# A change to a kernel

A Trainium2 kernel in Tile. Each change is traced through the code before it is run; then its result is given, and at the end why.

## The inputs

From the reference program:

~~~python
kernel_name = 'mk_decoder_preln_d2_seqx_r4_3b2358'
~~~

The reference program's inputs, by name, type and shape:

~~~text
x: float32 [16, 112, 512]
ctx_2048: float32 [16, 375, 512]
mask_BxSx4224_bf0: bool [16, 112, 1056]
L0_attn_weight_qkv: float32 [768, 512]
L0_attn_weight_proj: float32 [512, 512]
L0_xattn_ln_w: float32 [512]
L0_xattn_ln_b: float32 [512]
L0_xattn_wq: float32 [2048, 512]
L0_xattn_wq_scale: float32 []
L0_xattn_q_in_scale: float32 [512]
L0_xattn_wqx: float32 [2048, 512]
L0_xattn_wqx_scale: float32 []
L0_xattn_qx_in_scale: float32 [512]
L0_xattn_wk: float32 [1024, 512]
L0_xattn_wk_scale: float32 []
L0_xattn_k_in_scale: float32 [512]
L0_xattn_wv: float32 [1024, 512]
L0_xattn_wv_scale: float32 []
L0_xattn_v_in_scale: float32 [512]
L0_xattn_w_kv_x: float32 [2048, 512]
L0_xattn_qln_w: float32 [128]
L0_xattn_qln_b: float32 [128]
L0_xattn_kln_w: float32 [128]
L0_xattn_kln_b: float32 [128]
L0_xattn_qxln_w: float32 [128]
L0_xattn_qxln_b: float32 [128]
L0_xattn_kxln_w: float32 [128]
L0_xattn_kxln_b: float32 [128]
L0_xattn_wproj: float32 [512, 4096]
L0_xattn_proj_w_scale: float32 []
L0_xattn_proj_in_scale: float32 []
L0_xattn_proj_smooth: float32 [4096]
L0_ffn_gate_w: float32 [512, 8]
L0_ffn_w1: float32 [8, 512, 448]
L0_ffn_w2: float32 [8, 448, 512]
L0_ffn_w3: float32 [8, 512, 448]
L0_ffn_sw1: float32 [512, 448]
L0_ffn_sw2: float32 [448, 512]
L0_ffn_sw3: float32 [512, 448]
L0_ffn_expert_bias: float32 [8]
L1_attn_Wq: float32 [512, 512]
L1_attn_bq: float32 [512]
L1_attn_Wk: float32 [512, 512]
L1_attn_bk: float32 [512]
L1_attn_Wv: float32 [512, 512]
L1_attn_bv: float32 [512]
L1_attn_Wo: float32 [512, 512]
L1_attn_bo: float32 [512]
L1_xattn_wq: float32 [512, 512]
L1_xattn_wk: float32 [512, 512]
L1_xattn_wv: float32 [512, 512]
L1_xattn_wo: float32 [512, 512]
L1_ffn_W_up: float32 [2048, 512]
L1_ffn_W_gate: float32 [2048, 512]
L1_ffn_W_down: float32 [512, 2048]
~~~

## The kernel

This version passes the check below. Parts that the changes do not touch are left out, as marked.

~~~python
import math
from contextlib import ExitStack
import concourse.bass as bass
import concourse.tile as tile
from concourse import mybir
# ... lines 6 to 11 stand in the diff
AF = mybir.ActivationFunctionType
ALU = mybir.AluOpType
AX = mybir.AxisListType
PSUM = bass.MemoryType.PSUM
DRAM = bass.MemoryType.DRAM
P = 128
B, S, D = 16, 112, 512
SC = 375
CC = 125
NCH = 3
KC = D // P
GB = 4
NB = B // GB
NT = GB * S
E, HID = 8, 448
HC = 112
MW = 2 * KC * HID + 4 * D
MT = (2 * B * S + E * (P - 1)) // P
FQ = 4
SLOTS, SLOT = 4, 6144
NEG = -1.0e30
EPS = 1e-5
ROUND = 1.5 * 2.0**23
FP8_MAX = 448.0
V_LNW, V_LNB, V_INS, V_QLN, V_KLN, V_QXLN, V_KXLN, V_SMOOTH, V_BQ, V_BK, V_END = (
    0, 4, 8, 24, 26, 28, 30, 32, 64, 68, 72,
)
S_WQ, S_WK, S_WV, S_WQX, S_PIN, S_PW, S_END = 0, 1, 2, 3, 4, 5, 6
def bc(ap, shape):
    return ap.to_broadcast(shape)
class Ctx:
    pass
def chunks(slot, at, c, n, rows=P):
    return slot[:rows, at : at + c * n].rearrange("p (c n) -> p c n", c=c)
def row_stats(k, rows, t):
    nc, n = k.nc, len(rows)
    st = k.small.tile([t, n, 6], F32, tag="bn_st", name="bn_st")
    mv = k.small.tile([t, n, 2], F32, tag="bn_mv", name="bn_mv")
    rs = k.small.tile([t, n], F32, tag="bn_rs", name="bn_rs")
    for i, r in enumerate(rows):
        nc.vector.bn_stats(st[:, i, :], r)
        nc.vector.bn_aggr(mv[:, i, :], st[:, i, :])
    nc.scalar.activation(rs, mv[:, :, 1], AF.Sqrt, bias=k.eps[:t])
    nc.vector.reciprocal(rs, rs)
    return mv, rs
def normalize(k, dst, src, mv, rs, i):
    k.nc.vector.tensor_scalar(
        dst, src, mv[:, i, 0:1], rs[:, i : i + 1], ALU.subtract, ALU.mult
    )
def transposed(k, src, t):
    ps = k.psum.tile([P, KC, t], F32, tag="tr", name="ps_xt", bufs=2)
    for c in range(KC):
        k.nc.tensor.transpose(ps[:, c, :], src[:, c * P : (c + 1) * P], k.ident[:t, :t])
    return ps
def block_xt(k, wk, rows, t):
    nc = k.nc
    xt = wk.tile([P, KC, len(rows) * t], F32, tag="xt", name="xt", bufs=2)
    mv, rs = row_stats(k, rows, t)
    for i, r in enumerate(rows):
        xn = wk.tile([t, D], F32, tag="xn", name="xn", bufs=2)
        normalize(k, xn, r, mv, rs, i)
        nc.scalar.copy(xt[:, :, i * t : (i + 1) * t], transposed(k, xn, t))
    return xt
def softmax_rows(k, wk, ps, t, n, kk, scale, mask):
    nc = k.nc
    sc = wk.tile([t, n, kk], F32, tag="sm_s", name="sm_s", bufs=3)
    mx = k.small.tile([t, n], F32, tag="sm_m", name="sm_m")
    sm = k.small.tile([t, n], F32, tag="sm_d", name="sm_d")
    if mask is not None:
        nc.vector.scalar_tensor_tensor(
            sc, ps, scale, bc(mask.unsqueeze(1), [t, n, kk]), ALU.mult, ALU.add
        )
        src, scale = sc, 1.0
    else:
        src = ps
    nc.vector.tensor_reduce(mx, src, AX.X, ALU.max)
    nc.vector.tensor_tensor(sc, src, bc(mx.unsqueeze(2), [t, n, kk]), ALU.subtract)
    nc.scalar.activation(sc, sc, AF.Exp, scale=scale)
    nc.vector.tensor_reduce(sm, sc, AX.X, ALU.add)
    nc.vector.reciprocal(sm, sm)
    nc.gpsimd.tensor_tensor(sc, sc, bc(sm.unsqueeze(2), [t, n, kk]), ALU.mult)
    return sc
def narrow_heads(k, wk, xt, t, ng, qw, q_evac, kw, k_evac, v_of, scale, mask):
    nc, n = k.nc, ng * t
    at = wk.tile([P, KC, GB * t], F32, tag="at", name="at", bufs=2)
    for g in range(KC):
        qp = k.psum.tile([P, 512], F32, tag="mm", name="ps_q", bufs=3)
# ... lines 99 to 102 left out
        qt = wk.tile([P, GB * t], F32, tag="qt", name="qt", bufs=2)
        q_evac(qt[:, :n], qp[:, :n], g)
        kp = k.psum.tile([P, 512], F32, tag="mm", name="ps_k", bufs=3)
# ... lines 106 to 118 left out
            ps = k.psum.tile([t, 4, t], F32, tag="sc", name="ps_s", bufs=2)
            nc.tensor.matmul(ps, qt[:, tok], kd[:, :, tok], start=True, stop=True)
            pr = softmax_rows(k, wk, ps, t, 4, t, scale, mask)
            pt = k.psum.tile([t, 4, t], F32, tag="tr", name="ps_pt", bufs=2)
            for j in range(4):
                nc.tensor.transpose(pt[:, j, :], pr[:, j, :], k.ident[:t, :t])
            ptt = wk.tile([t, 4, t], F32, tag="ptt", name="ptt", bufs=2)
            nc.scalar.copy(ptt, pt)
            av = k.psum.tile([P, t], F32, tag="acc", name="ps_av", bufs=1)
# ... lines 128 to 134 left out
def out_rows(k, at, w, i, t, nk=KC):
    po = k.psum.tile([t, D], F32, tag="mm", name="ps_o", bufs=3)
# ... lines 137 to 147 left out
def stage_attn0(k):
    nc, slot = k.nc, k.slots["attn0", 0]
    wq = chunks(slot, 0, KC, 512)
    wkk = chunks(slot, 2048, KC, 128)
    wv = chunks(slot, 2560, KC, 128)
    wo = chunks(slot, 3072, KC, 512)
    with k.tc.tile_pool(name="s1", bufs=1) as wk:
# ... lines 155 to 171 left out
        rows = [k.x_rows[:, i, :] for i in range(total)]
        for i, row in enumerate(rows):
            nc.scalar.dma_start(out=row, in_=k.a["x_sb"][i * P : (i + 1) * P, :])
        for t0 in range(0, total, GB):
# ... lines 176 to 179 left out
                pv = k.psum.tile([P, P], F32, tag="mm", name="ps_v", bufs=3)
# ... lines 181 to 193 left out
            for i in range(ng):
                po = out_rows(k, at, wo, i, P)
                row = rows[t0 + i]
                nc.vector.tensor_tensor(row, row, po, ALU.add)
# ... lines 198 to 204 stand in the diff
        k.nc.sync.dma_start(out=k.x[:, b, :], in_=rows[b])
def to_fp8(k, y, m, t):
    nc = k.nc
    nc.vector.tensor_scalar(y, y, FP8_MAX, -FP8_MAX, ALU.min, ALU.max)
    nc.vector.tensor_scalar(m.bitcast(U16), y.bitcast(U16), 0x7F80, None, ALU.bitwise_and)
    nc.vector.tensor_scalar(m, m, 2.0**-6, 1.5 * 2.0**20, ALU.max, ALU.mult)
    nc.vector.tensor_tensor(t, y, m, ALU.add)
    nc.vector.tensor_tensor(t, t, m, ALU.subtract)
def head_norm(k, wk, x, t, n):
    nc = k.nc
    mean = k.small.tile([t, n], F32, tag=f"hn_m{n}", name="hn_m")
    var = k.small.tile([t, n], F32, tag=f"hn_v{n}", name="hn_v")
    sq = wk.tile([t, n, P], F32, tag="sq", name="sq", bufs=1)
    nc.vector.tensor_reduce(mean, x, AX.X, ALU.add)
    nc.vector.tensor_scalar(mean, mean, 1.0 / P, None, ALU.mult)
    nc.vector.tensor_tensor(x, x, bc(mean.unsqueeze(2), [t, n, P]), ALU.subtract)
    nc.scalar.activation(sq, x, AF.Square)
    nc.vector.tensor_reduce(var, sq, AX.X, ALU.add)
    nc.scalar.activation(var, var, AF.Sqrt, bias=k.eps[:t], scale=1.0 / P)
    nc.vector.reciprocal(var, var)
    nc.gpsimd.tensor_tensor(x, x, bc(var.unsqueeze(2), [t, n, P]), ALU.mult)
def scaled_shift(k, dst, src, at):
    k.nc.scalar.activation(
        dst, src, AF.Identity, bias=k.vec[:, at + 1 : at + 2], scale=k.vec[:, at : at + 1]
    )
def project_heads(k, wk, av, acc, wp, h0, first, last):
    nc = k.nc
    y = wk.tile([P, 4, S], BF16, tag="cat_y", name="cat_y", bufs=2)
    m = wk.tile([P, 4, S], BF16, tag="cat_m", name="cat_m", bufs=2)
    t = wk.tile([P, 4, S], F32, tag="cat_t", name="cat_t", bufs=2)
    nc.vector.tensor_tensor(
        y, av, bc(k.r_smooth[:, h0 : h0 + 4].unsqueeze(2), [P, 4, S]), ALU.mult
    )
    to_fp8(k, y, m, t)
    for h in range(4):
        nc.tensor.matmul(
            acc, t[:, h, :], wp[:, h, :], start=first and h == 0, stop=last and h == 3
        )
def add_scaled(k, b, acc):
# ... lines 244 to 331 stand in the diff
    nc.vector.tensor_reduce(mx, src, AX.X, ALU.max)
    nc.vector.tensor_scalar(mx, mx, -scale, None, ALU.mult)
    nc.scalar.activation(dst, src, AF.Exp, bias=mx, scale=scale, accum_out=sums)
def stage_fp8_cross(k):
    nc = k.nc
    slots = [k.slots["cross", q] for q in range(4)]
    scale = 1.0 / math.sqrt(P)
    with k.tc.tile_pool(name="s2b", bufs=1) as wk:
        for b in range(B):
            xq = wk.tile([P, KC, S], F32, tag="xq", name="xq", bufs=2)
# ... lines 342 to 344 left out
            acc = k.psum.tile([S, D], F32, tag="acc", name="ps_acc", bufs=1)
# ... lines 346 to 352 left out
                pq = k.psum.tile([S, 512], F32, tag="mm", name="ps_q", bufs=3)
# ... lines 354 to 360 left out
                    pkv = k.psum.tile([CC, 4, P], F32, tag="mm", name="ps_kv", bufs=3)
# ... lines 362 to 370 left out
                qt = wk.tile([P, 4, S], F32, tag="qt", name="qt", bufs=2)
                ps = k.psum.tile([P, 4, S], F32, tag="tr", name="ps_t", bufs=2)
# ... lines 373 to 375 left out
                kt = wk.tile([P, 2, SC], F32, tag="kt", name="kt", bufs=2)
                for g in range(2):
                    ps = k.psum.tile([P, NCH, CC], F32, tag="tr", name="ps_t", bufs=2)
# ... lines 379 to 386 left out
                    ps = k.psum.tile([S, SC], F32, tag="sc", name="ps_s", bufs=2)
                    nc.tensor.matmul(ps, qt[:, h, :], kt[:, h // 2, :], start=True, stop=True)
                    pr = wk.tile([S, SC], F32, tag="pr", name="pr", bufs=6)
# ... lines 390 to 396 left out
                ptt = wk.tile([CC, NCH, 4, S], F32, tag="ptt", name="ptt", bufs=1)
                for ch in range(NCH):
                    pt = k.psum.tile([CC, 4, S], F32, tag="tr", name="ps_pt", bufs=2)
# ... lines 400 to 404 left out
                av = k.psum.tile([P, 4, S], F32, tag="mm", name="ps_av", bufs=3)
# ... lines 406 to 420 left out
    bias = wk.tile([S, E], F32, tag="gbias", name="gbias")
    nc.sync.dma_start(out=bias, in_=k.a["gate_bias"].partition_broadcast(S))
    sh = [S, B, E]
# ... lines 424 to 431 left out
    ps = k.psum.tile(sh, F32, tag="acc", name="ps_g", bufs=1)
# ... lines 433 to 471 left out
    sh = [S, B, E]
# ... lines 473 to 481 left out
    within = k.psum.tile(sh, F32, tag="acc", name="ps_w", bufs=1)
# ... lines 483 to 485 left out
    per_b = k.psum.tile(sh, F32, tag="acc", name="ps_b", bufs=1)
    nc.tensor.matmul(per_b, ones, sel, start=True, stop=True)
    tot = new("g_tot", sh)
# ... lines 489 to 503 left out
    first = new("g_first", [S, E])
    nc.vector.tensor_tensor(first, end, nt, ALU.subtract)
    tiles = new("g_ti", [S, MT])
    nc.gpsimd.iota(
        tiles, pattern=[[1, MT]], base=0, channel_multiplier=0, allow_small_or_imprecise_dtypes=True
# ... lines 509 to 524 left out
    tab = k.psum.tile([P, 2, MT], F32, tag="acc", name="ps_tab", bufs=1)
    slots = []
# ... lines 527 to 537 left out
        slot = new(f"g_slot{i}", [S, B], I32)
        nc.vector.scalar_tensor_tensor(slot, t, float(P), pos, ALU.mult, ALU.add)
        slots.append(slot)
        what = new(f"g_what", [S, B, 2, MT])
        at = what[:, :, 0, :]
# ... lines 543 to 561 left out
    idx, weight = new("g_idx", [P, MT], I32), new("g_w", [P, MT])
# ... lines 563 to 569 left out
def moe_weights(slot):
    return (
        chunks(slot, 0, KC, HID), chunks(slot, KC * HID, KC, HID),
        chunks(slot, 2 * KC * HID, 4, D, HC),
    )
def shared_expert(k, wk, xt, g):
    nc = k.nc
    w1, w3, w2 = moe_weights(k.slots["shared", 0])
    tok = slice(g * NT, (g + 1) * NT)
    hs = []
    for f in range(4):
        cols = slice(f * HC, (f + 1) * HC)
        p1 = k.psum.tile([HC, NT], F32, tag="sc", name="ps_1", bufs=2)
        p3 = k.psum.tile([HC, NT], F32, tag="mm", name="ps_3", bufs=3)
        for pp, w in ((p1, w1), (p3, w3)):
            for c in range(KC):
                nc.tensor.matmul(pp, w[:, c, cols], xt[:, c, tok], start=c == 0, stop=c == 3)
        sl = wk.tile([P, NT], F32, tag="sl", name="sl", bufs=2)
# ... lines 588 to 591 left out
    for i in range(GB):
        b = g * GB + i
        po = k.psum.tile([S, D], F32, tag="mm", name="ps_o", bufs=3)
        for f in range(4):
            nc.tensor.matmul(
# ... lines 597 to 605 stand in the diff
    nc.scalar.copy(xt, transposed(k, xg, P))
    p1 = k.psum.tile([P, HID], F32, tag="sc", name="ps_1", bufs=2)
    p3 = k.psum.tile([P, HID], F32, tag="mm", name="ps_3", bufs=3)
    for pp, w in ((p1, w1), (p3, w3)):
        for c in range(KC):
            nc.tensor.matmul(pp, xt[:, c, :], w[:, c, :], start=c == 0, stop=c == 3)
    gate = weight[:, j : j + 1]
    sl = wk.tile([P, HID], F32, tag="sl", name="sl", bufs=2)
# ... lines 614 to 619 stand in the diff
    ht = wk.tile([HC, 4, P], F32, tag="ht", name="ht", bufs=2)
    nc.vector.tensor_copy(ht, ps)
    po = k.psum.tile([P, D], F32, tag="mm", name="ps_y", bufs=3)
# ... lines 623 to 629 stand in the diff
    with k.tc.tile_pool(name="s3", bufs=1) as wk:
        xt = wk.tile([P, KC, B * S], F32, tag="xts", name="xts")
        for g in range(NB):
            rows = [k.x[:, g * GB + i, :] for i in range(GB)]
            mv, rs = row_stats(k, rows, S)
            for i in range(GB):
                b = g * GB + i
                xn = wk.tile([P, D], F32, tag="row", name="xn", bufs=5)[:S]
# ... lines 638 to 641 left out
        idx, weight, slots, expert = routes(k, wk, hot, gate)
        for g in range(NB // 2):
            shared_expert(k, wk, xt, g)
        k.order = [n for n in range(SLOTS) if n != k.order[k.turn]]
        for j in range(MT):
            e = nc.sync.value_load(expert[:, j : j + 1], min_val=0, max_val=E - 1)
            slot = new_slot(k, "expert")
# ... lines 649 to 671 stand in the diff
        nc.gpsimd.memset(mask, 0.0)
        nc.gpsimd.affine_select(
            out=mask, in_=mask, pattern=[[-1, S]], compare_op=ALU.is_ge, fill=NEG,
            base=0, channel_multiplier=1,
        )
        rows = wk.tile([S, 2, D], F32, tag="rows", name="rows")
        nc.sync.dma_start(out=rows, in_=k.a["attn1_rows"].partition_broadcast(S))
        diagonals(k, wk, NT)
        def q_evac(dst, src, g):
            nc.vector.tensor_scalar(
                dst, src, k.vec[:, V_BQ + g : V_BQ + g + 1], root, ALU.add, ALU.mult
            )
        def k_evac(dst, src, g, j):
# ... lines 685 to 690 stand in the diff
                pv = out_rows(k, xt, wv, i, S)
                nc.vector.tensor_tensor(vn[:, i, :], pv, rows[:, 0, :], ALU.add)
            at = narrow_heads(
                k, wk, xt, S, GB,
# ... lines 695 to 699 left out
            for i in range(GB):
                b = g * GB + i
                po = out_rows(k, at, wo, i, S)
# ... lines 703 to 716 stand in the diff
            kt = wk.tile([P, KC, NT], F32, tag="kt", name="kt")
            for n, (dst, w) in enumerate(((qt, wq), (kt, wkk))):
                for f in range(KC):
                    pp = k.psum.tile([P, NT], F32, tag="mm", name="ps_p", bufs=3)
                    for c in range(KC):
                        nc.tensor.matmul(
                            pp, w[:, c, f * P : (f + 1) * P], xt[:, c, :],
# ... lines 724 to 734 stand in the diff
                nc.sync.dma_start(
                    out=cn, in_=k.a["ctx_2048"][b].rearrange("(a p) d -> p a d", p=CC)
                )
                vn = wk.tile([S, D], F32, tag="vn", name="vn", bufs=2)
                nc.scalar.copy(vn, out_rows(k, xt, wv, i, S))
                ps = k.psum.tile([S, SC + S], F32, tag="sc", name="ps_s", bufs=2)
# ... lines 741 to 748 left out
                pr = wk.tile([S, SC + S], F32, tag="pr", name="pr", bufs=2)
# ... lines 750 to 753 left out
                pt = k.psum.tile([CC, 4, S], F32, tag="tr", name="ps_pt", bufs=2)
# ... lines 755 to 759 left out
                ptt = wk.tile([CC, 4, S], F32, tag="ptt", name="ptt", bufs=2)
# ... lines 761 to 763 left out
                for f in range(KC):
# ... lines 765 to 769 left out
                    nc.tensor.matmul(
                        av[:, f, :], vn[:, cols], ptt[:S, NCH, :], start=False, stop=True
                    )
                at = wk.tile([P, KC, S], F32, tag="at", name="at", bufs=2)
# ... lines 774 to 855 stand in the diff
    at = 0
    for src in parts:
        n = src.shape[1]
        k.nc.sync.dma_start(out=slot[:, at : at + n], in_=src)
        at += n
# ... lines 861 to 871 stand in the diff
    stage_cross1, stage_ffn,
)
@with_exitstack
def program(ctx: ExitStack, tc: tile.TileContext, a, out):
# ... lines 876 to 880 left out
    k.wpool = ctx.enter_context(tc.tile_pool(name="weights", bufs=1))
    k.small = ctx.enter_context(tc.tile_pool(name="small", bufs=3))
    k.psum = ctx.enter_context(tc.tile_pool(name="psum", bufs=1, space=PSUM))
    dram = ctx.enter_context(tc.tile_pool(name="dram", bufs=1, space=DRAM))
# ... lines 885 to 890 stand in the diff
    k.eps = const.tile([P, 1], F32, tag="eps", name="eps")
    nc.gpsimd.memset(k.eps, EPS)
    k.vec = const.tile([P, V_END], F32, tag="vec", name="vec")
    nc.scalar.dma_start(out=k.vec, in_=a["vecs"])
# ... lines 895 to 897 left out
    nc.vector.reciprocal(k.r_ins, k.vec[:, V_INS : V_INS + 16])
    k.r_smooth = const.tile([P, 32], F32, tag="r_smooth", name="r_smooth")
    nc.vector.reciprocal(k.r_smooth, k.vec[:, V_SMOOTH : V_SMOOTH + 32])
    k.c_proj = const.tile([P, 1], F32, tag="c_proj", name="c_proj")
# ... lines 902 to 911 stand in the diff
    import numpy as np
    c = np.ascontiguousarray
    def kxm(w):
        n, kk = w.shape
        return w.T.reshape(kk // P, P, n).transpose(1, 0, 2)
    def pack(*parts):
        return np.concatenate([w.reshape(P, -1) for w in parts], axis=1)
# ... lines 919 to 922 left out
    def four(w, q):
        n = w.shape[0] // 4
        return w[n * q : n * (q + 1)]
# ... lines 926 to 941 left out
    got = {
# ... lines 943 to 947 left out
        "cross_w": np.stack([cross_w(q) for q in range(4)]),
        "ffn_w": np.stack([ffn_w(q) for q in range(FQ)]),
        "vecs": np.concatenate([v.reshape(-1, P).T for v in cols], axis=1),
        "scalars": np.stack([i[f"L0_xattn_{n}"].reshape(()) for n in scalars])[None],
# ... lines 952 to 960 stand in the diff
    w1, w2, w3, sw1, sw2, sw3 = (i[f"L0_ffn_{n}"] for n in ("w1", "w2", "w3", "sw1", "sw2", "sw3"))
    got["L0_ffn_gate_w"] = i["L0_ffn_gate_w"]
    got["shared_w"] = expert_w(sw1, sw3, sw2)[None]
    got["moe_w"] = np.stack([expert_w(w1[e], w3[e], w2[e]) for e in range(E)])
# ... lines 965 to 980 left out
~~~

## The check

Each version is built for the chip and then run in the instruction-level simulator with its race detector on. The run must end, and the outputs must be finite and agree with the reference within bounds. A version can fail by a data race, a semaphore race, a deadlock, NaN or inf, wrong values, a read of memory that it has not written, or a refusal by the build. The simulator fills memory that was never written with NaN and refuses most reads of bytes that still belong to an earlier tile. Tile gives a tile its slot at its first write; tiles of one tag take their slots in the order in which the code first writes them, while other ready work may be reordered; a deadlock over slots is found when the kernel is built. The race detector takes semaphore waits and drains, with what follows from them, as order. Queue order serves between TensorE's matmuls and transposes, except in the row-tile case below; on another engine it does not order a compute instruction's write after an earlier compute instruction's read, whatever the distance. It also counts as data races, when nothing orders them, two engines on one PSUM bank and 32-partition quadrant, reads included; two matmuls from different row tiles of one tiling mode into one bank and quadrant; and two Pool instructions in which different Q7 cores both read or both write the same 16 partitions, the cores being counted from each operand's start partition. A wait on an engine's compute instruction covers its earlier compute instructions. Most reads of SBUF or PSUM bytes last written under another tensor's name are refused, padding included.

## Change 1, to the kernel above

~~~diff
--- before.py
+++ after.py
@@ -6,6 +6,7 @@
 from concourse._compat import with_exitstack
 from concourse.masks import make_identity
 F32 = mybir.dt.float32
+F32R = mybir.dt.float32r
 BF16 = mybir.dt.bfloat16
 U16 = mybir.dt.uint16
 I32 = mybir.dt.int32
@@ -198,7 +199,6 @@
                 nc.sync.dma_start(
                     out=k.x_dram[(t0 + i) * P : (t0 + i + 1) * P, :], in_=row
                 )
-    load_next(k)
 def load_residual(k):
     rows = k.x_dram.rearrange("(s b) d -> b s d", b=B)
     for b in range(B):
@@ -244,88 +244,211 @@
     k.nc.vector.scalar_tensor_tensor(
         k.x[:, b, :], acc, k.c_proj[:S], k.x[:, b, :], ALU.mult, ALU.add
     )
+def rsqrt(k, dst, src, scale, bias):
+    nc, n = k.nc, src.free_size()
+    nc.gpsimd.tensor_scalar(dst, src, scale, bias, ALU.mult, ALU.add)
+    nc.gpsimd.tensor_tensor(
+        dst, dst, bc(k.minus_half[: dst.shape[0]], [dst.shape[0], n]), ALU.pow
+    )
+def round_fp8(k, wk, y, dst, scale=None):
+    nc = k.nc
+    m = wk.tile([P, 4, S], BF16, tag="r8_m", name="r8_m", bufs=2)
+    t = wk.tile([P, 4, S], F32, tag="r8_t", name="r8_t", bufs=2)
+    nc.vector.tensor_scalar(y, y, FP8_MAX, -FP8_MAX, ALU.min, ALU.max)
+    nc.vector.tensor_scalar(m.bitcast(U16), y.bitcast(U16), 0x7F80, None, ALU.bitwise_and)
+    nc.vector.tensor_scalar(m, m, 2.0**-6, 1.5 * 2.0**20, ALU.max, ALU.mult)
+    nc.vector.tensor_tensor(t, y, m, ALU.add)
+    nc.gpsimd.tensor_tensor(dst, t, m, ALU.subtract)
+class SelfWeights:
+    PARTS = ((0, 512, 0), (2048, 256, 4), (3072, 256, 8), (4096, 512, None))
+    def __init__(self, k, q, wk=None):
+        homes = (3, 0) if q % 2 else (1, 2)
+        self.hi, self.lo = (new_slot(k, "self", F32R, n) for n in homes)
+        spare = None if wk else new_slot(k, "raw", F32, 3)
+        for n in range(3):
+            if wk:
+                raw = wk.tile([P, 2048], F32, tag="raw", name="raw", bufs=2)
+            else:
+                raw = spare[:, 2048 * n : 2048 * (n + 1)]
+            k.nc.sync.dma_start(out=raw, in_=k.a["self_w"][q][:, 2048 * n : 2048 * (n + 1)])
+            for at, width, scale in self.PARTS:
+                if at // 2048 == n:
+                    self.part(k, raw[:, at % 2048 : at % 2048 + 4 * width], at, width, scale)
+    def part(self, k, raw, at, width, scale):
+        nc = k.nc
+        w = raw.rearrange("p (c n) -> p c n", c=4)
+        for c in range(4):
+            col = k.c_proj if scale is None else k.w_cols[:, scale + c : scale + c + 1]
+            nc.scalar.activation(w[:, c], w[:, c], AF.Copy, scale=col)
+        if at < 3072:
+            heads = raw.rearrange("p (h d) -> p h d", d=P)
+            n = heads.shape[1]
+            mean = k.small.tile([P, n], F32, tag="w_mean", name="w_mean")
+            nc.vector.tensor_reduce(mean, heads, AX.X, ALU.add)
+            nc.vector.tensor_scalar(mean, mean, 1.0 / P, None, ALU.mult)
+            nc.vector.tensor_tensor(heads, heads, bc(mean.unsqueeze(2), [P, n, P]), ALU.subtract)
+        for c in range(4):
+            cols = slice(at + c * width, at + (c + 1) * width)
+            nc.scalar.copy(self.hi[:, cols], w[:, c])
+            nc.gpsimd.tensor_tensor(
+                self.lo[:, cols], w[:, c], self.hi[:, cols].bitcast(F32), ALU.subtract
+            )
+    def get(self, what):
+        at, width, _ = self.PARTS[what]
+        return [chunks(w, at, 4, width) for w in (self.hi, self.lo)]
+def two_parts(k, out, lhs, w, first=True, last=True):
+    n = w[0].shape[1]
+    for c in range(n):
+        for i in range(2):
+            k.nc.tensor.matmul(
+                out, lhs(c), w[i][:, c, :], start=first and c == 0 and i == 0,
+                stop=last and c == n - 1 and i == 1,
+            )
+def quantize(k, wk, b):
+    nc = k.nc
+    x = k.x[:, b, :]
+    st = k.small.tile([S, 6], F32, tag="qz_st", name="qz_st")
+    mv = k.small.tile([S, 2], F32, tag="qz_mv", name="qz_mv")
+    rs = k.small.tile([S, 1], F32, tag="qz_rs", name="qz_rs")
+    nc.vector.bn_stats(st, x)
+    nc.vector.bn_aggr(mv, st)
+    rsqrt(k, rs, mv[:, 1:2], 1.0 + EPS, EPS * EPS)
+    xn = wk.tile([S, D], F32, tag="xn", name="xn", bufs=2)
+    nc.vector.tensor_scalar(xn, x, mv[:, 0:1], rs, ALU.subtract, ALU.mult)
+    ps = transposed(k, xn, S)
+    xq = wk.tile([P, 3, KC, S], F32R, tag="xq", name="xq", bufs=2)
+    for v in range(4):
+        y = wk.tile([P, 4, S], BF16, tag="r8_y", name="r8_y", bufs=3)
+        for c in range(KC):
+            at = 4 * v + c
+            nc.scalar.activation(
+                y[:, c, :], ps[:, c, :], AF.Identity, bias=k.q_bias[:, at : at + 1],
+                scale=k.q_gain[:, at : at + 1],
+            )
+        if v < 3:
+            round_fp8(k, wk, y, xq[:, v])
+        else:
+            xqx = wk.tile([P, KC, S], F32, tag="xqx", name="xqx", bufs=1)
+            round_fp8(k, wk, y, xqx)
+            cols = k.vec[:, V_INS + 12 : V_INS + 16]
+            nc.gpsimd.tensor_tensor(xqx, xqx, bc(cols.unsqueeze(2), [P, KC, S]), ALU.mult)
+            nc.sync.dma_start(out=k.xqx_dram[b], in_=xqx)
+    nc.sync.dma_start(out=k.xq_dram[b], in_=xq.bitcast(F32))
+    return xq
+class SelfUnit:
+    def __init__(self, k, wk, q, b, w, xq):
+        self.k, self.wk, self.q, self.b, self.w, self.xq = k, wk, q, b, w, xq
+    def project(self):
+        k, wk, nc, xq = self.k, self.wk, self.k.nc, self.xq
+        pq = k.psum.tile([S, 4, P], F32, tag="mm", name="ps_q", bufs=3)
+        two_parts(k, pq, lambda c: xq[:, 0, c, :], self.w.get(0))
+        pkv = k.psum.tile([S, 4, P], F32, tag="mm", name="ps_kv", bufs=3)
+        for i in (1, 2):
+            two_parts(k, pkv[:, 2 * i - 2 : 2 * i, :], lambda c: xq[:, i, c, :], self.w.get(i))
+        self.v = wk.tile([S, 2, P], F32, tag="v", name="v", bufs=4)
+        sq = wk.tile([S, 6, P], F32, tag="sq", name="sq", bufs=1)
+        var = k.small.tile([S, 6], F32, tag="su_v", name="su_v")
+        self.qk = wk.tile([S, 6, P], F32, tag="qk", name="qk", bufs=2)
+        nc.scalar.activation(sq[:, :4], pq, AF.Square)
+        nc.vector.tensor_reduce(var[:, :4], sq[:, :4], AX.X, ALU.add)
+        nc.scalar.activation(sq[:, 4:], pkv[:, :2, :], AF.Square)
+        nc.vector.tensor_reduce(var[:, 4:], sq[:, 4:], AX.X, ALU.add)
+        rsqrt(k, var, var, 1.0 / P, EPS)
+        for at, n, ps in ((0, 4, pq), (4, 2, pkv[:, :2, :])):
+            nc.vector.tensor_tensor(
+                self.qk[:, at : at + n], ps, bc(var[:, at : at + n].unsqueeze(2), [S, n, P]),
+                ALU.mult,
+            )
+        nc.scalar.copy(self.v, pkv[:, 2:, :])
+    def transpose(self):
+        k, wk, nc = self.k, self.wk, self.k.nc
+        self.qt = wk.tile([P, 4, S], F32, tag="qt", name="qt", bufs=2)
+        self.kt = wk.tile([P, 2, S], F32, tag="kt", name="kt", bufs=2)
+        for dst, h0, n, at in ((self.qt, 0, 4, V_QLN), (self.kt, 4, 2, V_KLN)):
+            ps = k.psum.tile([P, n, S], F32, tag="tr", name="ps_t", bufs=2)
+            for h in range(n):
+                nc.tensor.transpose(ps[:, h, :], self.qk[:, h0 + h, :], k.ident[:S, :S])
+            scaled_shift(k, dst, ps, at)
+    def scores(self):
+        k, wk, nc = self.k, self.wk, self.k.nc
+        scale = 1.0 / math.sqrt(P)
+        ps = k.psum.tile([S, 4, S], F32, tag="sc", name="ps_s", bufs=2)
+        for h in range(4):
+            nc.tensor.matmul(
+                ps[:, h, :], self.qt[:, h, :], self.kt[:, h // 2, :], start=True, stop=True
+            )
+        mx = k.small.tile([S, 4], F32, tag="su_m", name="su_m")
+        sums = k.small.tile([S, 4], F32, tag="su_s", name="su_s")
+        self.pr = wk.tile([S, 4, S], F32, tag="pr", name="pr", bufs=3)
+        nc.vector.tensor_reduce(mx, ps, AX.X, ALU.max)
+        nc.vector.tensor_scalar(mx, mx, -scale, None, ALU.mult)
+        for h in range(4):
+            nc.scalar.activation(
+                self.pr[:, h, :], ps[:, h, :], AF.Exp, bias=mx[:, h : h + 1], scale=scale,
+                accum_out=sums[:, h : h + 1],
+            )
+        nc.vector.reciprocal(sums, sums)
+        nc.gpsimd.tensor_tensor(self.pr, self.pr, bc(sums.unsqueeze(2), [S, 4, S]), ALU.mult)
+    def transpose_probs(self):
+        k, wk, nc = self.k, self.wk, self.k.nc
+        ps = k.psum.tile([S, 4, S], F32, tag="tr", name="ps_pt", bufs=2)
+        for h in range(4):
+            nc.tensor.transpose(ps[:, h, :], self.pr[:, h, :], k.ident[:S, :S])
+        self.pt = wk.tile([S, 4, S], F32, tag="pt", name="pt", bufs=2)
+        nc.scalar.copy(self.pt, ps)
+    def values(self):
+        k, wk, nc = self.k, self.wk, self.k.nc
+        av = k.psum.tile([P, 4, S], F32, tag="sc", name="ps_av", bufs=2)
+        for g in range(2):
+            nc.tensor.matmul(
+                av[:, 2 * g : 2 * g + 2, :], self.v[:, g, :], self.pt[:, 2 * g : 2 * g + 2, :],
+                start=True, stop=True,
+            )
+        y = wk.tile([P, 4, S], BF16, tag="r8_y", name="r8_y", bufs=3)
+        smooth = k.r_smooth[:, 4 * self.q : 4 * self.q + 4]
+        nc.vector.tensor_tensor(y, av, bc(smooth.unsqueeze(2), [P, 4, S]), ALU.mult)
+        self.o = wk.tile([P, 4, S], F32R, tag="r8_o", name="r8_o", bufs=2)
+        round_fp8(k, wk, y, self.o)
+    def output(self):
+        k, nc = self.k, self.k.nc
+        acc = k.psum.tile([S, D], F32, tag="acc", name="ps_acc", bufs=1)
+        two_parts(k, acc, lambda h: self.o[:, h, :], self.w.get(3))
+        nc.vector.tensor_tensor(k.x[:, self.b, :], k.x[:, self.b, :], acc, ALU.add)
 def stage_fp8_self(k):
     nc = k.nc
-    slots = [k.slots["self", q] for q in range(4)]
     with k.tc.tile_pool(name="s2a", bufs=1) as wk:
-        for b in range(B):
-            z = k.x[:, b, :]
-            for i in range(2):
-                mv, rs = row_stats(k, [z], S)
-                xn = wk.tile([S, D], F32, tag=f"xn{i}", name=f"xn{i}", bufs=2)
-                normalize(k, xn, z, mv, rs, 0)
-                z = xn
-            ps = transposed(k, z, S)
-            ln = wk.tile([P, KC, S], F32, tag="ln", name="ln", bufs=2)
-            col = lambda at: bc(k.vec[:, at : at + KC].unsqueeze(2), [P, KC, S])
-            nc.vector.tensor_tensor(ln, ps, col(V_LNW), ALU.mult)
-            nc.vector.tensor_tensor(ln, ln, col(V_LNB), ALU.add)
-            sh = [P, 4, KC, S]
-            y = wk.tile(sh, BF16, tag="xq_y", name="xq_y")
-            m = wk.tile(sh, BF16, tag="xq_m", name="xq_m")
-            xq = wk.tile(sh, F32, tag="xq", name="xq", bufs=2)
-            by = lambda v: bc(v.rearrange("p (v c) -> p v c", v=4).unsqueeze(3), sh)
-            nc.vector.tensor_tensor(y, bc(ln.unsqueeze(1), sh), by(k.r_ins), ALU.mult)
-            to_fp8(k, y, m, xq)
-            nc.gpsimd.tensor_tensor(xq, xq, by(k.vec[:, V_INS : V_INS + 16]), ALU.mult)
-            nc.sync.dma_start(out=k.xqx_dram[b], in_=xq[:, 3])
-            acc = k.psum.tile([S, D], F32, tag="acc", name="ps_acc", bufs=1)
-            for q in range(4):
-                wq = chunks(slots[q], 0, KC, 512)
-                wkk = chunks(slots[q], 2048, KC, 256)
-                wv = chunks(slots[q], 3072, KC, 256)
-                wp = chunks(slots[q], 4096, KC, 512)
-                qk = wk.tile([S, 6, P], F32, tag="qk", name="qk", bufs=2)
-                v = wk.tile([S, 2, P], F32, tag="v", name="v", bufs=2)
-                pq = k.psum.tile([S, 512], F32, tag="mm", name="ps_q", bufs=3)
-                for c in range(KC):
-                    nc.tensor.matmul(pq, xq[:, 0, c, :], wq[:, c, :], start=c == 0, stop=c == 3)
-                nc.scalar.activation(
-                    qk[:, 0:4, :], pq.rearrange("p (h d) -> p h d", d=P), AF.Copy,
-                    scale=k.scal[:S, S_WQ : S_WQ + 1],
-                )
-                pkv = k.psum.tile([S, 4, P], F32, tag="mm", name="ps_kv", bufs=3)
-                for at, w in ((0, wkk), (2, wv)):
-                    for c in range(KC):
-                        nc.tensor.matmul(
-                            pkv[:, at : at + 2, :], xq[:, 1 + at // 2, c, :], w[:, c, :],
-                            start=c == 0, stop=c == 3,
-                        )
-                nc.scalar.activation(
-                    qk[:, 4:6, :], pkv[:, 0:2, :], AF.Copy, scale=k.scal[:S, S_WK : S_WK + 1]
-                )
-                nc.scalar.activation(
-                    v, pkv[:, 2:4, :], AF.Copy, scale=k.scal[:S, S_WV : S_WV + 1]
-                )
-                head_norm(k, wk, qk, S, 6)
-                qt = wk.tile([P, 4, S], F32, tag="qt", name="qt", bufs=2)
-                kt = wk.tile([P, 2, S], F32, tag="kt", name="kt", bufs=2)
-                for dst, h0, n, at in ((qt, 0, 4, V_QLN), (kt, 4, 2, V_KLN)):
-                    ps = k.psum.tile([P, n, S], F32, tag="tr", name="ps_t", bufs=2)
-                    for h in range(n):
-                        nc.tensor.transpose(ps[:, h, :], qk[:, h0 + h, :], k.ident[:S, :S])
-                    scaled_shift(k, dst, ps, at)
-                ps = k.psum.tile([S, 4, S], F32, tag="sc", name="ps_s", bufs=2)
-                for h in range(4):
-                    nc.tensor.matmul(
-                        ps[:, h, :], qt[:, h, :], kt[:, h // 2, :], start=True, stop=True
-                    )
-                pr = softmax_rows(k, wk, ps, S, 4, S, 1.0 / math.sqrt(P), None)
-                pt = k.psum.tile([S, 4, S], F32, tag="tr", name="ps_pt", bufs=2)
-                for h in range(4):
-                    nc.tensor.transpose(pt[:, h, :], pr[:, h, :], k.ident[:S, :S])
-                ptt = wk.tile([S, 4, S], F32, tag="ptt", name="ptt", bufs=2)
-                nc.scalar.copy(ptt, pt)
-                av = k.psum.tile([P, 4, S], F32, tag="mm", name="ps_av", bufs=3)
-                for g in range(2):
-                    nc.tensor.matmul(
-                        av[:, 2 * g : 2 * g + 2, :], v[:, g, :], ptt[:, 2 * g : 2 * g + 2, :],
-                        start=True, stop=True,
-                    )
-                project_heads(k, wk, av, acc, wp, 4 * q, q == 0, q == 3)
-                if b == B - 1:
+        units, w = [], k.self_w
+        for n in range(4 * B + 3):
+            q, b = divmod(n, B)
+            at = lambda i: units[n - i] if 0 <= n - i < 4 * B else None
+            if q < 4:
+                if b == 0 and q > 0:
+                    w = k.next_w
+                if q == 0:
+                    xq = quantize(k, wk, b)
+                else:
+                    xq = wk.tile([P, 3, KC, S], F32R, tag="xq", name="xq", bufs=2)
+                    nc.sync.dma_start(out=xq.bitcast(F32), in_=k.xq_dram[b])
+                units.append(SelfUnit(k, wk, q, b, w, xq))
+                units[n].project()
+            if at(1):
+                at(1).scores()
+            if at(2):
+                at(2).transpose_probs()
+            if at(3):
+                at(3).output()
+            if at(2):
+                at(2).values()
+            if at(0):
+                at(0).transpose()
+            if b == 3 and q < 4:
+                if q < 3:
+                    k.next_w = SelfWeights(k, q + 1, wk)
+                if q == 3:
                     load_next(k)
-            add_scaled(k, b, acc)
+                    load_next(k)
+    load_next(k)
+    load_next(k)
 def exp_rows(k, dst, src, scale, sums):
     nc, t = k.nc, dst.shape[0]
     mx = k.small.tile([t, 1], F32, tag="ex_m", name="ex_m", bufs=4)
@@ -597,9 +720,9 @@
                 po, hs[f][:HC, i * S : (i + 1) * S], w2[:, f, :], start=f == 0, stop=f == 3
             )
         nc.vector.tensor_tensor(k.x[:, b, :], k.x[:, b, :], po, ALU.add)
-def expert_tile(k, wk, j, slot, idx, weight):
-    nc = k.nc
-    w1, w3, w2 = moe_weights(slot)
+def expert_up(k, wk, j, slot, idx, weight):
+    nc = k.nc
+    w1, w3, _ = moe_weights(slot)
     xg = wk.tile([P, D], F32, tag="row", name="xg", bufs=5)
     gather(k, xg, k.xn_dram, idx[:, j : j + 1])
     xt = wk.tile([P, KC, P], F32, tag="xgt", name="xgt", bufs=2)
@@ -614,6 +737,10 @@
     h = wk.tile([P, HID], F32, tag="h", name="h", bufs=5)
     nc.scalar.activation(sl, p1, AF.Silu, scale=gate)
     nc.vector.scalar_tensor_tensor(h, p3, gate, sl, ALU.mult, ALU.mult)
+    return h
+def expert_down(k, wk, j, slot, h):
+    nc = k.nc
+    w2 = moe_weights(slot)[2]
     ps = k.psum.tile([HC, 4, P], F32, tag="tr", name="ps_ht", bufs=2)
     for f in range(4):
         nc.tensor.transpose(ps[:, f, :], h[:, f * HC : (f + 1) * HC], k.ident)
@@ -623,7 +750,7 @@
     for f in range(4):
         nc.tensor.matmul(po, ht[:, f, :], w2[:, f, :], start=f == 0, stop=f == 3)
     y = wk.tile([P, D], F32, tag="row", name="y", bufs=5)
-    nc.scalar.copy(y, po)
+    nc.vector.tensor_copy(y, po)
     nc.scalar.dma_start(out=k.y_dram[j * P : (j + 1) * P, :], in_=y)
 def stage_moe(k):
     nc = k.nc
@@ -649,23 +776,30 @@
             nc.sync.dma_start(
                 out=slot[:, : MW], in_=k.a["moe_w"][bass.ds(e, 1)].rearrange("o p n -> (o p) n")
             )
-            expert_tile(k, wk, j, slot, idx, weight)
+            now = (j, slot, expert_up(k, wk, j, slot, idx, weight))
+            if j > 0:
+                expert_down(k, wk, *then)
+            then = now
+        expert_down(k, wk, *then)
         for g in range(NB // 2, NB):
             shared_expert(k, wk, xt, g)
+        k.ternary.homes = [k.order[(k.turn + 1) % 3]]
+        k.ternary.homes += [n for n in range(SLOTS) if n not in k.order]
+        k.ternary.homes += [k.order[(k.turn + 2) % 3], k.order[k.turn]]
         for _ in range(3):
             load_next(k)
-        rest = [k.order[(k.turn + 1 + n) % 3] for n in range(3)]
-        k.order, k.turn = [n for n in range(SLOTS) if n not in rest] + rest, -1
         for b in range(B):
             for slot in slots:
                 y = wk.tile([P, D], F32, tag="row", name="yg", bufs=5)[:S]
                 gather(k, y, k.y_dram, slot[:, b : b + 1])
                 nc.vector.tensor_tensor(k.x[:, b, :], k.x[:, b, :], y, ALU.add)
-        load_next(k)
+def layer1_weights(k, first):
+    return [
+        chunks(k.slots["layer1", n // 3], 2048 * (n % 3), KC, D) for n in range(first, first + 4)
+    ]
 def stage_attn1(k):
     nc = k.nc
-    wq, wkk = (chunks(k.slots["attn1", 0], 2048 * i, KC, D) for i in range(2))
-    wv, wo = (chunks(k.slots["attn1", 1], 2048 * i, KC, D) for i in range(2))
+    wq, wkk, wv, wo = layer1_weights(k, 0)
     root = 1.0 / math.sqrt(math.sqrt(32.0))
     with k.tc.tile_pool(name="s4", bufs=1) as wk:
         mask = wk.tile([S, S], F32, tag="mask", name="mask")
@@ -685,6 +819,7 @@
             bias = k.vec[32 * j : 32 * j + 32, V_BK + g : V_BK + g + 1]
             nc.vector.tensor_scalar(dst, src, bias, root, ALU.add, ALU.mult)
         for g in range(NB):
+            k.ternary.add_up(g)
             xt = block_xt(k, wk, [k.x[:, g * GB + i, :] for i in range(GB)], S)
             vn = wk.tile([S, GB, D], F32, tag="vn", name="vn")
             for i in range(GB):
@@ -703,14 +838,13 @@
                 ob = wk.tile([S, D], F32, tag="ob", name="ob", bufs=2)
                 nc.vector.tensor_tensor(ob, po, rows[:, 1, :], ALU.add)
                 nc.gpsimd.tensor_tensor(k.x[:, b, :], k.x[:, b, :], ob, ALU.add)
-    load_next(k)
-    load_next(k)
 def stage_cross1(k):
     nc = k.nc
-    wq, wkk = (chunks(k.slots["cross1", 0], 2048 * i, KC, D) for i in range(2))
-    wv, wo = (chunks(k.slots["cross1", 1], 2048 * i, KC, D) for i in range(2))
+    wq, wkk, wv, wo = layer1_weights(k, 4)
     scale = 1.0 / math.sqrt(D)
     with k.tc.tile_pool(name="s5", bufs=1) as wk:
+        k.ternary.scales(wk)
+        todo = [(q, m) for q in (0, 1) for m in range(3)]
         for g in range(NB):
             xt = block_xt(k, wk, [k.x[:, g * GB + i, :] for i in range(GB)], S)
             qt = wk.tile([P, KC, NT], F32, tag="qt", name="qt")
@@ -724,11 +858,11 @@
                             start=c == 0, stop=c == 3,
                         )
                     (nc.vector.tensor_copy if n else nc.scalar.copy)(dst[:, f, :], pp)
-            if g == NB - 1:
-                load_next(k)
             for i in range(GB):
                 b = g * GB + i
                 tok = slice(i * S, (i + 1) * S)
+                if todo and b % 2:
+                    k.ternary.load(wk, *todo.pop(0), k.slots["layer1", 2][:, 4096:])
                 ct = wk.tile([P, KC, SC], F32, tag="ct", name="ct", bufs=2)
                 nc.sync.dma_start(out=ct, in_=k.a["ctx_t"][b])
                 cn = wk.tile([CC, NCH, D], F32, tag="cn", name="cn", bufs=2)
@@ -774,82 +908,119 @@
                 nc.scalar.copy(at, av)
                 po = out_rows(k, at, wo, 0, S)
                 nc.vector.tensor_tensor(k.x[:, b, :], k.x[:, b, :], po, ALU.add)
-    load_next(k)
-def stage_ffn(k):
-    nc = k.nc
-    slots = [k.slots["ffn", q] for q in range(FQ)]
-    with k.tc.tile_pool(name="s6", bufs=1) as wk:
-        sums = wk.tile([P, 3, FQ], F32, tag="sums", name="sums")
-        for q in range(FQ):
-            nc.vector.tensor_reduce(
-                sums[:, :, q], slots[q].rearrange("p (m n) -> p m n", m=3), AX.X, ALU.add,
-                apply_absolute_value=True,
-            )
-        tot = wk.tile([P, 3], F32, tag="tot", name="tot")
-        nc.vector.tensor_reduce(tot, sums, AX.X, ALU.add)
+class Ternary:
+    def __init__(self, k, pool):
+        self.k, self.slots = k, {}
+        self.sums = pool.tile([P, 3, FQ], F32, tag="t_sums", name="t_sums")
+        self.s = pool.tile([P, 3], F32, tag="t_s", name="t_s")
+        self.half = pool.tile([P, 2, 3], F32, tag="t_half", name="t_half")
+    def part(self, q, m):
+        return self.k.a["ffn_w"][q][:, 2048 * m : 2048 * (m + 1)]
+    def add_up(self, q):
+        nc = self.k.nc
+        slot = new_slot(self.k, "sum", F32, self.homes[1])
+        for m in range(3):
+            w = slot[:, 2048 * m : 2048 * (m + 1)]
+            nc.sync.dma_start(out=w, in_=self.part(q, m))
+            nc.scalar.activation(w, w, AF.Abs, accum_out=self.sums[:, m, q : q + 1])
+    def scales(self, wk):
+        nc = self.k.nc
+        tot = wk.tile([P, 3], F32, tag="t_tot", name="t_tot")
+        nc.vector.tensor_reduce(tot, self.sums, AX.X, ALU.add)
         ones = wk.tile([P, P], F32, tag="ones", name="ones")
         nc.gpsimd.memset(ones, 1.0)
-        pt = k.psum.tile([P, 3], F32, tag="acc", name="ps_tot", bufs=1)
+        pt = self.k.psum.tile([P, 3], F32, tag="acc", name="ps_tot", bufs=1)
         nc.tensor.matmul(pt, ones, tot, start=True, stop=True)
-        sc = wk.tile([P, 3], F32, tag="scale", name="scale")
-        rc = wk.tile([P, 3], F32, tag="rscale", name="rscale")
-        nc.vector.tensor_scalar(sc, pt, 1.0 / (4 * D * D), 1e-8, ALU.mult, ALU.add)
-        nc.vector.reciprocal(rc, sc)
-        def ternary(q, m):
-            w = slots[q][:, 2048 * m : 2048 * (m + 1)]
-            t = wk.tile([P, 2048], F32, tag="tern", name="tern", bufs=2)
-            nc.vector.tensor_scalar(t, w, rc[:, m : m + 1], ROUND, ALU.mult, ALU.add)
-            nc.vector.tensor_scalar(t, t, ROUND, 1.0, ALU.subtract, ALU.min)
-            nc.vector.tensor_scalar(t, t, -1.0, sc[:, m : m + 1], ALU.max, ALU.mult)
-            nc.gpsimd.tensor_tensor(t, t, w, ALU.subtract)
-            nc.gpsimd.tensor_tensor(w, w, t, ALU.add)
+        nc.vector.tensor_scalar(self.s, pt, 1.0 / (4 * D * D), 1e-8, ALU.mult, ALU.add)
+        for i, f in enumerate((0.5, -0.5)):
+            nc.vector.tensor_scalar(self.half[:, i], self.s, f, None, ALU.mult)
+    def load(self, wk, q, m, w):
+        nc = self.k.nc
+        if m == 0:
+            self.slots[q] = new_slot(self.k, "ffn", F32R, self.homes[q])
+        nc.sync.dma_start(out=w, in_=self.part(q, m))
+        neg = wk.tile([P, 2048], BF16, tag="neg", name="neg", bufs=1)
+        nc.vector.tensor_scalar(neg, w, self.half[:, 1, m : m + 1], None, ALU.is_lt)
+        nc.vector.scalar_tensor_tensor(
+            self.slots[q][:, 2048 * m : 2048 * (m + 1)], w, self.half[:, 0, m : m + 1], neg,
+            ALU.is_gt, ALU.subtract,
+        )
+def halves(k, hi, lo, x):
+    k.nc.scalar.copy(hi, x)
+    k.nc.vector.tensor_tensor(lo, x, hi.bitcast(F32), ALU.subtract)
+def stage_ffn(k):
+    nc, t = k.nc, k.ternary
+    with k.tc.tile_pool(name="s6", bufs=1) as wk:
+        todo = [(q, m) for q in (2, 3) for m in range(3)]
         for g in range(NB):
-            xt = block_xt(k, wk, [k.x[:, g * GB + i, :] for i in range(GB)], S)
-            hs = []
-            for q in range(FQ):
-                if g == 0:
-                    ternary(q, 0)
-                    ternary(q, 1)
-                wu = chunks(slots[q], 0, KC, 512)
-                wg = chunks(slots[q], 2048, KC, 512)
-                h = wk.tile([P, 4, NT], F32, tag="h", name="h", bufs=5)
-                for f in range(4):
-                    cols = slice(f * P, (f + 1) * P)
-                    pu = k.psum.tile([P, NT], F32, tag="sc", name="ps_u", bufs=2)
-                    pg = k.psum.tile([P, NT], F32, tag="tr", name="ps_g", bufs=2)
-                    for pp, w in ((pu, wu), (pg, wg)):
-                        for c in range(KC):
+            rows = [k.x[:, g * GB + i, :] for i in range(GB)]
+            xt = wk.tile([P, 2, KC, NT], F32R, tag="xt", name="xt", bufs=2)
+            mv, rs = row_stats(k, rows, S)
+            for i, r in enumerate(rows):
+                xn = wk.tile([S, D], F32, tag="xn", name="xn", bufs=2)
+                normalize(k, xn, r, mv, rs, i)
+                ps = k.psum.tile([P, KC, S], F32, tag="sc", name="ps_xt", bufs=2)
+                for c in range(KC):
+                    nc.tensor.transpose(ps[:, c, :], xn[:, c * P : (c + 1) * P], k.ident[:S, :S])
+                tok = slice(i * S, (i + 1) * S)
+                halves(k, xt[:, 0, :, tok], xt[:, 1, :, tok], ps)
+            out = [
+                k.psum.tile([S, D], F32, tag="mm" if i < 3 else "acc", name="ps_o", bufs=3 if i < 3 else 1)
+                for i in range(GB)
+            ]
+            def down(n, h):
+                q, f = divmod(n, 4)
+                wd = chunks(t.slots[q], 4096, 4, D)
+                for i in range(GB):
+                    for part in range(2):
+                        nc.tensor.matmul(
+                            out[i], h[:, part, i * S : (i + 1) * S], wd[:, f, :],
+                            start=n == 0 and part == 0, stop=n == 4 * FQ - 1 and part == 1,
+                        )
+            for n in range(4 * FQ):
+                q, f = divmod(n, 4)
+                if todo and f == 0:
+                    for m in range(3):
+                        w = wk.tile([P, 2048], F32, tag="tern", name="tern", bufs=2)
+                        t.load(wk, *todo.pop(0), w)
+                cols = slice(f * P, (f + 1) * P)
+                pu = k.psum.tile([P, NT], F32, tag="sc", name="ps_u", bufs=2)
+                pg = k.psum.tile([P, NT], F32, tag="tr", name="ps_g", bufs=2)
+                for m, pp in enumerate((pu, pg)):
+                    w = chunks(t.slots[q], 2048 * m, KC, 512)
+                    for c in range(KC):
+                        for part in range(2):
                             nc.tensor.matmul(
-                                pp, w[:, c, cols], xt[:, c, :], start=c == 0, stop=c == 3
+                                pp, w[:, c, cols], xt[:, part, c, :],
+                                start=c == 0 and part == 0, stop=c == 3 and part == 1,
                             )
-                    sl = wk.tile([P, NT], F32, tag="sl", name="sl", bufs=2)
-                    nc.scalar.activation(sl, pu, AF.Silu)
-                    nc.vector.tensor_tensor(h[:, f, :], sl, pg, ALU.mult)
-                hs.append(h)
-            if g == 0:
-                for q in range(FQ):
-                    ternary(q, 2)
+                sl = wk.tile([P, NT], F32, tag="sl", name="sl", bufs=2)
+                nc.scalar.activation(sl, pu, AF.Silu, scale=t.s[:, 0:1])
+                hf = wk.tile([P, NT], F32, tag="hf", name="hf", bufs=2)
+                nc.vector.scalar_tensor_tensor(hf, pg, t.s[:, 1:2], sl, ALU.mult, ALU.mult)
+                h = wk.tile([P, 2, NT], F32R, tag="h", name="h", bufs=3)
+                halves(k, h[:, 0], h[:, 1], hf)
+                if n > 0:
+                    down(n - 1, then)
+                then = h
+            down(n, then)
             for i in range(GB):
                 b = g * GB + i
-                po = k.psum.tile([S, D], F32, tag="mm", name="ps_o", bufs=3)
-                for q in range(FQ):
-                    wd = chunks(slots[q], 4096, 4, D)
-                    for f in range(4):
-                        nc.tensor.matmul(
-                            po, hs[q][:, f, i * S : (i + 1) * S], wd[:, f, :],
-                            start=q == 0 and f == 0, stop=q == FQ - 1 and f == 3,
-                        )
                 xo = wk.tile([S, D], F32, tag="xo", name="xo", bufs=2)
-                nc.vector.tensor_tensor(xo, po, k.x[:, b, :], ALU.add)
+                nc.vector.scalar_tensor_tensor(
+                    xo, out[i], t.s[:S, 2:3], k.x[:, b, :], ALU.mult, ALU.add
+                )
                 nc.sync.dma_start(out=k.out[b], in_=xo)
-def new_slot(k, what):
-    k.turn = (k.turn + 1) % len(k.order)
-    return k.wpool.tile([P, SLOT], F32, tag=f"slot{k.order[k.turn]}", name=f"w_{what}")
+def new_slot(k, what, dt=F32, n=None):
+    if n is None:
+        k.turn = (k.turn + 1) % len(k.order)
+        n = k.order[k.turn]
+    return k.wpool.tile([P, SLOT], dt, tag=f"slot{n}", name=f"w_{what}")
 def load_next(k):
     if not k.loads:
         return
     what, i = k.loads.pop(0)
-    w = k.a[f"{what}_w"][i]
+    w = k.a["layer1_2_w"] if (what, i) == ("layer1", 2) else k.a[f"{what}_w"][i]
     n = w.shape[-1]
     parts = [w[:, at : min(at + 2048, n)] for at in range(0, n, 2048)]
     slot = new_slot(k, what)
@@ -861,11 +1032,9 @@
     k.slots[what, i] = slot
 LOADS = (
     [("attn0", 0)]
-    + [("self", q) for q in range(4)]
     + [("cross", q) for q in range(4)]
     + [("shared", 0)]
-    + [(what, i) for what in ("attn1", "cross1") for i in range(2)]
-    + [("ffn", q) for q in range(FQ)]
+    + [("layer1", i) for i in range(3)]
 )
 STAGES = (
     stage_attn0, load_residual, stage_fp8_self, stage_fp8_cross, stage_moe, stage_attn1,
@@ -885,6 +1054,7 @@
     k.x_dram = dram.tile([B * S, D], F32, tag="x_dram", name="x_dram")
     k.xn_dram = dram.tile([B * S, D], F32, tag="xn_dram", name="xn_dram")
     k.y_dram = dram.tile([MT * P, D], F32, tag="y_dram", name="y_dram")
+    k.xq_dram = dram.tile([B, P, 3, KC, S], F32, tag="xq_dram", name="xq_dram")
     k.xqx_dram = dram.tile([B, P, KC, S], F32, tag="xqx_dram", name="xqx_dram")
     k.ident = const.tile([P, P], F32, tag="ident", name="ident")
     make_identity(nc, k.ident)
@@ -902,10 +1072,24 @@
     nc.vector.tensor_tensor(
         k.c_proj, k.scal[:, S_PIN : S_PIN + 1], k.scal[:, S_PW : S_PW + 1], ALU.mult
     )
+    k.ternary = Ternary(k, const)
     k.x_rows = const.tile([P, B, D], F32, tag="x", name="x")
     k.x = k.x_rows[:S]
-    for _ in range(SLOTS):
-        load_next(k)
+    k.minus_half = const.tile([P, 1], F32, tag="mhalf", name="mhalf")
+    nc.gpsimd.memset(k.minus_half, -0.5)
+    k.q_gain, k.q_bias, k.w_cols = (
+        const.tile([P, 16], F32, tag=n, name=n) for n in ("q_gain", "q_bias", "w_cols")
+    )
+    four = lambda v: v.rearrange("p (v c) -> p v c", v=4)
+    for dst, at in ((k.q_gain, V_LNW), (k.q_bias, V_LNB)):
+        row = bc(k.vec[:, at : at + KC].unsqueeze(1), [P, 4, KC])
+        nc.vector.tensor_tensor(four(dst), four(k.r_ins), row, ALU.mult)
+    nc.vector.tensor_tensor(
+        four(k.w_cols), four(k.vec[:, V_INS : V_INS + 16]),
+        bc(k.scal[:, S_WQ : S_WQ + 4].unsqueeze(2), [P, 4, KC]), ALU.mult,
+    )
+    load_next(k)
+    k.self_w = SelfWeights(k, 0)
     for stage in STAGES:
         stage(k)
 def laid_out(i):
@@ -952,9 +1136,10 @@
         "gate_bias": i["L0_ffn_expert_bias"][None],
         "attn1_rows": np.stack([i["L1_attn_bv"], i["L1_attn_bo"]])[None],
     }
-    for what, names in (("attn1", "Wq Wk Wv Wo"), ("cross1", "wq wk wv wo")):
-        w = [kxm(i[f"L1_{what.replace('cross', 'xattn')[:-1]}_{n}"]) for n in names.split()]
-        got[f"{what}_w"] = np.stack([pack(*w[:2]), pack(*w[2:])])
+    names = [f"attn_W{n}" for n in "qkvo"] + [f"xattn_w{n}" for n in "qkvo"]
+    w = [kxm(i[f"L1_{n}"]) for n in names]
+    got["layer1_w"] = np.stack([pack(*w[3 * n : 3 * n + 3]) for n in range(2)])
+    got["layer1_2_w"] = pack(*w[6:])
     def expert_w(w1, w3, w2):
         w2 = np.pad(w2.reshape(4, HC, D).transpose(1, 0, 2), ((0, P - HC), (0, 0), (0, 0)))
         return pack(kxm(w1.T), kxm(w3.T), w2)
~~~

### Trace

1. Hunks in order.
- `F32R` is added, and `load_next` at the end of `stage_attn0` goes.
- The fp8 self stage becomes `rsqrt`, `round_fp8`, `SelfWeights`, `two_parts`, `quantize`, `SelfUnit` and a skewed loop of 67 trips. It uses PSUM tags mm, sc, tr, acc, pool s2a and the new DRAM tile `xq_dram`.
- `expert_tile` splits into up and down, and down runs one expert late.
- `k.ternary.homes` is set, and layer-1 weights become three slots.
- `add_up` is in attn1. `scales` and `load` are in cross1.
- `stage_ffn` is rewritten with two F32R parts. `new_slot` takes a dtype and home. LOADS shrinks, and constants and host packing are added.

2. Slots at the start. `load_next` puts attn0 in slot 0, turn 0. `SelfWeights(k, 0)` has homes (1, 2) and raw in slot 3; an explicit `n` leaves turn alone. It reads `w_cols` and `c_proj`, both written just above. Trip n=3 builds q=1 in (3, 0): the raw reads and attn0 are already issued, so both release.

3. Are weights replaced under a running unit? Unit 15 (the last of q=0) has `output()` at n=18; `next_w` for q=2 into (1, 2) is written at n=19 (q=1, b=3). At n=35, q=3 takes (3, 0); unit 31 was output at n=34. At n=51 two `load_next` put cross 0 and 1 in slots 1 and 2; unit 47 was output at n=50. After the loop cross 2 and 3 go to slots 3 and 0, behind unit 63's output at n=66. No tile waits on a later reader.

4. Skewed pools. At trip n: project(n), scores(n-1), transpose_probs(n-2), output(n-3), values(n-2), transpose(n).
- `v` has 4 buffers and lives over n, n-1, n-2.
- `qt` (2) is read by scores before the next transpose writes.
- `pr` (3) has two live; `r8_o` (2) is written by values after output has read the older one.
- mm needs pq and pkv of 3; sc carries scores then av; tr is freed by copies; acc is evacuated in the same call. No cycle over slots appears.

5. Accumulation bits. `pkv[:, 0:2]` closes before `pkv[:, 2:4]` starts. The second start clears bits but not data, as the Trainium skill's PSUM page states, so the first group's finished sums stay.

6. Algebra of quantize. The double norm is 1/sqrt((v+e)(v/(v+e)+e)) = 1/sqrt(v(1+e)+e²), which is `rsqrt(..., 1.0 + EPS, EPS * EPS)`. `q_gain` and `q_bias` are r_ins times LNW and LNB. The input scale moves into `w_cols`, columns 4v+c times scal[v]; PARTS takes 0, 4, 8 for q, k, v. Variant 3 still multiplies by V_INS+12. Values agree up to rounding.

7. Head mean. `at < 3072` covers q (16 groups of 128) and k (8). The mean over d is linear in the weights, so subtracting it per row gives centred heads; `rsqrt(var, 1/P, EPS)` on the sum of squares matches `head_norm`. `c_proj` is folded into part 4096, so `output` adds acc plainly.

8. Does quantize see an already updated x? Only q=0 quantizes, at n=b; x[b] is first added to at n=b+3. Later q read `k.xq_dram[b]`, written in full at q=0. A read-after-write through a DRAM tile is tracked by Tile.

9. F32R operands. Both matmul operands are F32R in two_parts and stage_ffn. The Trainium skill says a float32r destination of a DMA always casts, which only Pool's queue may do; both xq DMAs bitcast to F32, so none casts. A build check that rounded producers feed F32R matmuls could dislike the bitcast reload; the Trainium skill does not say. The reloaded values are fp8, exact in any rounding. Pool's `ALU.pow` on SBUF operands touches no PSUM: var and mv are SBUF tiles.

10. PSUM engines. In project, ACT copies `pkv[:, 2:]` while VectorE multiplies `pkv[:, :2]`: one bank, two engines. Both are in one tile, and Tile serializes same-bank pairs of engines within a tensor.

11. MoE. MT = 4600 // 128 = 35. At entry turn=1 (shared in slot 1, one load in the cross stage, in lines left out but consistent with the old counts), order [0,2,3]. Experts use 3, 0, 2, ...; down(j-1) comes after up(j), and expert j+2 is the next user of j-1's slot. After 35, turn=0. homes = [2, 1, 3, 0]. Three loads: layer1 0 in slot 2, 1 in slot 3, 2 in slot 0.

12. Layer 1. Chunks n=0..3 sit at (0: q,k,v), (1, 0: o); 4..7 at (1: 2048, 4096), (2: 0, 2048). The packing `w[3n:3n+3]` and `w[6:]` matches. `add_up` uses slot 1 after the last shared expert. `load` in cross1 at b=1,3,...,11 fills q=0 in slot 2 (attn1 finished) and q=1 in slot 1. Scratch `[:, 4096:]` of layer1 2 is unused by weights and written by DMA before its reads. In stage_ffn, q=2 loads at n=0 into slot 3 and q=3 at n=4 into slot 0, both freed by cross1 and both before use at n=8 and n=12.

13. Ternary values. (w > s/2) - (w < -s/2) is 1, 0 or -1. s0 scales Silu's input, s1 pg, s2 the output. `sums` gets all 12 cells from add_up g=0..3 before `scales`. `exp_rows` already relies on accum_out replacing, so nothing needs clearing.

14. FFN PSUM. out[0..2] take mm's three, out[3] acc; pu and the transposes use sc, pg uses tr: 8 banks. The next group's out is first written in down(0), after evacuation. `start` falls at n=0 part 0, `stop` at n=15 part 1. h has 3 buffers with two live.

15. Space. Slots 98304 and x 32768 leave about 81700 of about 212800. New s6: 28672 + 4096 + 16384 + 4096 + 3584 + 3584 + 10752 + 4096 = 75264; the old s6 had 14336 + 4096 + 16384 + 35840 + 3584 + 4096 + 512 = 78848, which fitted. s2a: xn 4096, xq 10752, r8_y/m/t 8064, xqx 1792, v 4096, sq 3072, qk 6144, qt/kt 5376, pr 5376, pt 3584, r8_o 3584, raw 16384 = 72320. Constants and small tiles grow by roughly 1 KiB, inside the 3.5 KiB saved. s5's printed tiles with neg and ones come to about 77 KB, also below; its unseen tiles cannot be counted.

16. Forecast. No printed line gives a race, a cycle or a wrong value. The riskiest new access is the reuse of slots under skewed units, closed by `at(3).output()` running at least one trip before each `b == 3` rebuild. What remains is the builder's view of F32R fed by a bitcast DMA, of Pool pow, and s5's space. A pass is expected.

Verdict before the run: it passes the check (chance of passing: 73 in 100).

### Result

The version passed the check. It also gave the right result on a Trainium2 chip.

## Why change 1 passed

A near version deadlocked:

~~~text
DeadlockException: Deadlock detected!
Tile raw_5280 (needed by I-5281, InstDMACopy from kernel.py::274) is waiting for a slot of tag 'raw' (without tag= or offset=, a tile's tag is its name) of pool 's2a' (bufs=2); all of that tag's slots are held by raw_5232, raw_5250.
Tile w_self_5230 (needed by I-5242, InstTensorCopy from kernel.py::293) is waiting for a slot of tag 'slot1' of pool 'weights' (bufs=1); all of that tag's slots are held by w_cross_2209.
Tile xq_6680 (needed by I-6681, InstDMACopy from kernel.py::432) is waiting for a slot of tag 'xq' (without tag= or offset=, a tile's tag is its name) of pool 's2a' (bufs=2); all of that tag's slots are held by xq_6482, xq_6581.
[cut]
~~~

From that version to this one:

~~~diff
--- before.py
+++ after.py
@@ -200,5 +200,4 @@
                     out=k.x_dram[(t0 + i) * P : (t0 + i + 1) * P, :], in_=row
                 )
-    load_next(k)
 def load_residual(k):
     rows = k.x_dram.rearrange("(s b) d -> b s d", b=B)
~~~

The easiest place to break was slot ownership across the self stage. `SelfWeights` takes fixed homes, `(3, 0) if q % 2 else (1, 2)`, while `load_next` walks the ring through `k.turn`. With attn0 in slot 0, a further load would take slot 1.

The passing version has no `load_next(k)` after `stage_attn0`. The first cross load comes at n=51 (q=3, b=3), after q=2's last unit, 47, was output at n=50. Slots 1 and 2 therefore serve q=0, then q=2, then cross 0 and 1.

The near version kept that call. Its `w_cross` tile (`w_cross_2209`) got slot 1 once q=0 was done, and q=2's `w_self_5230`, due at n=19, found the slot held. The cross weights are read only in `stage_fp8_cross`, coded after the self stage, so the slot stays held. The `raw` tiles then stay held, likely because `part` cannot copy into the blocked slot. The waits for `raw_5280` and `xq_6680` are likely consequences.

The deciding rule comes from the message and Tile's slot rule: a tag with `bufs=1` passes on only when its holder's readers have run, and tiles of a tag are first written in code order. The deadlock is found while building, so the near version yields no program.

The trace in hindsight. Step 3 decided it: its trip numbers (18, 19, 34, 35, 50, 51) recount correctly, and its order q=0, q=2, then cross 0 in slot 1 is what the near version broke. Step 2 set the turn that makes this so. Step 1 notes the removed `load_next`, but nothing states what it would have held. 

Step 11 rested in part on a left-out shared load. Step 13 leaned on `exp_rows` for accumulator behaviour. Step 15 left s5's unseen tiles uncounted.

The result settles step 9's doubt about the bitcast reload and Pool `ALU.pow`, and shows that the space suffices.

To carry over. When some tiles take fixed homes and others a rotating slot of the same single-buffer tags, list each tag's tiles in first-write order and check that every holder's last reader is coded before the next tile's first write. A load moved ahead of a stage that still reuses its slot can close a cycle.
